# A change to a kernel

A Trainium2 kernel in raw Bass. Each change is traced through the code before it is run; then its result is given, and at the end why.

## The inputs

From the reference program:

~~~python
kernel_name = 'mk_adaln_attn_ffn_d1_seqx_r4_c42ec9'
~~~

The reference program's inputs, by name, type and shape:

~~~text
x: float32 [128, 64, 256]
cond_512: float32 [128, 128]
L0_cond_weight: float32 [256, 256]
L0_cond_bias: float32 [256]
L0_cond_affine_w: float32 [256, 128]
L0_cond_affine_b: float32 [256]
L0_attn_norm_g: float32 [256]
L0_attn_norm_b: float32 [256]
L0_attn_Wq: float32 [256, 1024]
L0_attn_Wkv: float32 [256, 2048]
L0_attn_q_scale: float32 [64]
L0_attn_k_scale: float32 [64]
L0_attn_null_kv: float32 [16, 4, 64]
L0_attn_Wout: float32 [1024, 256]
L0_cond2_k_aff_w: float32 [256, 128]
L0_cond2_k_aff_b: float32 [256]
L0_cond2_k_w: float32 [256, 256]
L0_cond2_k_b: float32 [256]
L0_cond2_o_aff_w: float32 [256, 128]
L0_cond2_o_aff_b: float32 [256]
L0_cond2_o_w: float32 [256, 256]
L0_cond2_o_b: float32 [256]
L0_ffn_signatures_raw: float32 [64, 256]
L0_ffn_knot_values: float32 [8]
L0_ffn_temperature: float32 [1]
L0_ffn_compress_w1: float32 [256, 64]
L0_ffn_compress_b1: float32 [64]
L0_ffn_compress_w2: float32 [64, 2]
L0_ffn_compress_b2: float32 [2]
L0_ffn_spline_w1: float32 [64, 2, 16]
L0_ffn_spline_b1: float32 [64, 16]
L0_ffn_spline_w2: float32 [64, 16, 1]
L0_ffn_spline_b2: float32 [64, 1]
L0_ffn_directions: float32 [64, 256]
L0_ffn_norm_gamma: float32 [256]
L0_ffn_norm_beta: float32 [256]
L0_ffn_output_scale: float32 [1]
~~~

## The kernel

This version passes the check below. Parts that the changes do not touch are left out, as marked.

~~~python
import concourse.bass as bass
from concourse import mybir
from contextlib import ExitStack
def adaln_attention_ffn(nc: bass.Bass, A: dict, out: bass.AP):
    f32, bf16 = mybir.dt.float32, mybir.dt.bfloat16
    ALU, ACT, AX = mybir.AluOpType, mybir.ActivationFunctionType, mybir.AxisListType.X
    NB, L, C = A["x"].shape
    P = 128
    BT = P // L
    T = NB * L // P
    CK = C // P
    H, DH = 16, 64
# ... lines 13 to 17 left out
    INNER = H * DH
# ... lines 19 to 21 left out
    QG = 4
    DP = 32
    NT, NC = 64, 8
    TPC = NT // NC
    KN = 8
    GRID = 16
    CH = 64
    NS = NC + NT
    GATH = 2 * GRID + GRID + GRID + 1 + C
# ... lines 31 to 33 left out
    with ctx:
        def sb(name, shape, dt=f32):
            return ctx.enter_context(nc.sbuf_tensor(name, shape, dt))
        sems = {}
        def S(name):
            if name not in sems:
                sems[name] = ctx.enter_context(nc.semaphore(name))
            return sems[name]
        def wait(eng, name, t, by=1):
            eng.wait_ge(S(name), (t + 1) * by)
        def wait_part(eng, name, t, k, of):
            eng.wait_ge(S(name), t * of + k)
        def wait_before(eng, name, t, back=1, by=1):
            if isinstance(t, int) and t < back:
                return
            eng.wait_ge(S(name), (t + 1 - back) * by)
        def wait_dma(eng, name, t, p):
            eng.wait_ge(S(name + "_even" * (not p) + "_odd" * p), (t - p) * 8 + 16)
        def wait_dma_before(eng, name, t, p):
            if isinstance(t, int) and t < 2:
                return
            eng.wait_ge(S(name + "_even" * (not p) + "_odd" * p), (t - p) * 8)
        def D(name, p):
            return S(name + "_even" * (not p) + "_odd" * p)
        ident = sb("ident", [P, P])
# ... lines 59 to 68 left out
        wsc = sb("wsc", [P, CK, NS + CH])
# ... lines 70 to 75 left out
        xin = sb("xin", [P, 2, C])
# ... lines 77 to 80 left out
        sq = sb("sq", [P, INNER])
        kn = sb("kn", [P, INNER])
        qn = sb("qn", [P, INNER])
# ... lines 84 to 88 left out
        on = sb("on", [P, INNER])
# ... lines 90 to 101 left out
        nrg = sb("nrg", [P, 2, H])
        rn = sb("rn", [P, 2, H])
        mhalf = sb("mhalf", [P, H])
        eps = sb("eps", [P, 1])
        pad = sb("pad", [P, 1])
# ... lines 107 to 110 left out
        x1 = sb("x1", [P, 2, C])
# ... lines 112 to 116 left out
        kT = sb("kT", [P, QG, P])
        E = sb("E", [P, QG, QG, P])
        ET = sb("ET", [P, QG, QG, P])
        mx2 = sb("mx2", [P, QG, QG])
# ... lines 121 to 133 stand in the diff
        pb = ctx.enter_context(nc.psum_tensor("pb", [P, 512], f32))
# ... lines 135 to 141 stand in the diff
            return dram[bass.ds(t, 1), :, :].rearrange(
                "o (g k) (h d) -> (o k h) g d", k=TG, h=H)
        def plain(dram, t):
            return dram[bass.ds(t, 1), :, :].rearrange("o p c -> (o p) c")
        def bc(ap, axis, n):
            u = ap.unsqueeze(axis)
            shape = list(u.shape)
            shape[axis] = n
            return u.broadcast_to(shape)
        def two(bank, lo):
            return bank[:, lo:lo + C].rearrange("p (k q) -> p k q", k=CK)
# ... lines 153 to 155 left out
        w2 = ET[:, :, :, :].rearrange("p a b c -> p (a b c)")[:, 0:3 * CK * C].rearrange(
# ... lines 157 to 173 left out
        dnw = oT[:, :, :].rearrange("p a b -> p (a b)")[:, 0:3 * CK * NB].rearrange(
# ... lines 175 to 181 stand in the diff
                sp.dma_start(dst, src).then_inc(S("weights"), 16)
                n[0] += 1
# ... lines 184 to 199 left out
            ld(wv[:, :, :], A["Wv"].rearrange("(k p) n -> p k n", p=P))
            ld(wout[:, :, :], A["L0_attn_Wout"].rearrange("(r p) n -> p r n", p=P))
# ... lines 202 to 442 stand in the diff
        block = ctx.enter_context(nc.Block())
        @block.sync
        def _(sp):
# ... lines 446 to 449 left out
            def step(i, p):
                if live(i, 4):
                    t = i - 4
                    wait(sp, "o2_done", t)
# ... lines 454 to 473 stand in the diff
                    sp.dma_start(plain(x1d, t), x1[:, 1 - p, :]).then_inc(D("x1_out", 1 - p), 16)
# ... lines 475 to 483 stand in the diff
            pe.wait_ge(S("weights"), 16 * LOADS)
# ... lines 485 to 516 left out
            def to_T(dst, src):
                for k in range(CK):
                    last = nc.tensor.transpose(dst[:, k, :], src[:, k * P:(k + 1) * P], ident[:, :])
                return last
# ... lines 521 to 534 left out
            yTsf = yTs[:, :, :, :].rearrange("p k b l -> p k (b l)")
# ... lines 536 to 543 stand in the diff
                    mm(pc[:, :], identb[:, :], offs, start=True, stop=False, skip_group_check=True)
                    for q in range(QG):
                        z = kT[g4 * DP:g4 * DP + DM, q, :]
                        last = mm(pc[:, q * P:(q + 1) * P], z, z, start=False, stop=(q == QG - 1),
                                  skip_group_check=True)
                    last.then_inc(S("gram"), 1)
                def e_T(g4):
# ... lines 551 to 555 left out
                    for q in range(QG):
                        last = nc.tensor.transpose(pc[:, q * P:(q + 1) * P], E[:, g4, q, :], ident[:, :])
                    last.then_inc(S("eT"), 1)
# ... lines 559 to 564 stand in the diff
                        wait_part(pe, "qT_done", i - 1, 1, 2)
                    to_T(two(pa[:, 0, :], 0), xin[:, p, :]).then_inc(S("xT"), 1)
                if o:
                    wait_part(pe, "et_done", to, QG, QG)
                    for q in range(QG):
                        for g4 in range(QG):
                            last = mm(pc[g4 * DP:(g4 + 1) * DP, q * P:(q + 1) * P],
# ... lines 572 to 577 stand in the diff
                    wait_before(pe, "x1_done", ta)
# ... lines 579 to 589 left out
                if a:
                    wait(pe, "xm_done", i)
# ... lines 592 to 598 stand in the diff
                    wait_dma(pe, "v2_in", tc, 1 - p)
# ... lines 600 to 650 left out
                if a:
                    wait(pe, "xnT_done", i)
                    for h in range(2):
                        wait_part(pe, "vbd_done", i, h + 1, 2)
# ... lines 655 to 666 stand in the diff
                if at_:
                    wait(pe, "on_done", ta)
# ... lines 669 to 692 left out
                if d:
# ... lines 694 to 700 stand in the diff
                    wait(pe, "qn_done", i)
                    four(pa[:, 0, :], qn, 0).then_inc(S("qT_mm"), 1)
                if c:
                    e_T(2)
                if a:
                    wait_part(pe, "kbd_done", i, 1, 2)
                    four(pa[:, 1, :], qn, 4).then_inc(S("qT_mm"), 1)
# ... lines 708 to 714 stand in the diff
            act.wait_ge(S("weights"), 16 * LOADS)
            act.wait_ge(S("style_mm"), 1)
            for m, col in enumerate((AB0, AB1, AB2)):
                for k in range(CK):
                    last = fn(sty[:, m, k, :], pa[:, m, k * NB:(k + 1) * NB], ACT.Identity,
                              bias=cols[:, col, k:k + 1], scale=(float(P) ** -0.5 if m == 0 else 1.0))
# ... lines 721 to 723 left out
            for m, w in enumerate((wc, wk2, wo2)):
                fn(w2[:, m, :, :], w[:, :, :], ACT.Square).then_inc(S("squares"), 1)
            act.wait_ge(S("demod_in"), 1)
            fn(drt, dsq, ACT.Sqrt).then_inc(S("demod_sqrt"), 1)
# ... lines 728 to 735 stand in the diff
                    fn(sq[:, cols_], pa[:, 2 - 2 * h, :], ACT.Square)
                    fn((kn if name == "k" else qn)[:, cols_], pa[:, 2 - 2 * h, :], ACT.Copy)\
# ... lines 738 to 751 left out
                def queries(h):
                    wait_part(act, "qT_mm", i, h + 1, 2)
                    fn(qT[:, 4 * h:4 * h + 4, :].rearrange("p r t -> p (r t)"), pa[:, h, :], ACT.Identity,
                       bias=0.0, scale=qks[:, 0:1]).then_inc(S("qT_done"), 1)
                def et(g4):
                    wait_part(act, "eT", tc, g4 + 1, QG)
                    fn(ET[:, g4, :, :].rearrange("p b c -> p (b c)"), pc[:, :], ACT.Copy)\
                        .then_inc(S("et_done"), 1)
                if a:
                    wait_before(act, "x1T", i, 2)
# ... lines 762 to 767 stand in the diff
                        .then_inc(S("kT_done"), 1)
                if a:
# ... lines 770 to 775 stand in the diff
                if c:
# ... lines 777 to 817 left out
                    et(0)
# ... lines 819 to 834 stand in the diff
            chain = [0]
            def link(ins):
                chain[0] += 1
                ins.then_inc(S("vector_chain"), 1)
                dve.wait_ge(S("vector_chain"), chain[0])
            for s in range(BT):
                v.memset(kbd[:, s, :, :], 0.0)
            for p in range(2):
# ... lines 843 to 848 stand in the diff
            dve.wait_ge(S("zeros"), 1)
# ... lines 850 to 854 left out
                        last = v.memset(vbd[rows, p, s, :, e, DH:V1], 1.0)
# ... lines 856 to 861 stand in the diff
            link(v.tensor_tensor(sg2, sg1, sig, ALU.subtract))
            link(v.tensor_tensor(wsc[:, :, NC:NS], sig, sg2, ALU.add))
# ... lines 864 to 894 left out
            v.tensor_scalar(qks[:, 0:1], qks[:, 0:1], 8.0, None, ALU.mult).then_inc(S("setup_dve"), 1)
            dve.wait_ge(S("setup_dve"), 1)
            def modulate(dst, src, table, t):
# ... lines 898 to 907 stand in the diff
                    v.tensor_reduce(mx2[:, g4, :], src, AX, ALU.max).then_inc(S("mix_max"), 1)
# ... lines 909 to 922 left out
                def unit(name, n, buf):
                    wait(dve, name + "_rsqrt", i)
                    z = buf[:, :].rearrange("p (h d) -> p h d", d=DH)
                    v.tensor_tensor(z, z, bc(rn[:, n, :], 2, DH), ALU.mult).then_inc(S(name + "n_done"), 1)
# ... lines 927 to 932 stand in the diff
                        .then_inc(S("av_done"), 1)
                if at_:
                    wait(dve, "sim_mm", ta)
# ... lines 936 to 979 left out
                if a:
                    wait(dve, "y_nat", i)
                    v.bn_stats(st6[:, :], pa[:, 1, 0:C]).then_inc(S("y_st6"), 1)
# ... lines 983 to 988 stand in the diff
                    wait(dve, "kxT_mm", tb)
                    modulate(kxd_, two(pb, C), dem[:, 1, :, :], tb).then_inc(S("kx_dem"), 1)
# ... lines 991 to 1014 left out
                if at_:
# ... lines 1016 to 1029 left out
                    v.tensor_tensor(on[:, 12 * DH:].rearrange("p (h d) -> p h d", d=DH), tail[:, :, 0:DH],
                                    bc(rden[:, 12:16], 2, DH), ALU.mult).then_inc(S("on_done"), 1)
                    v.tensor_tensor(pn[:, :, :], pnr[:, :, :], bc(rden[:, :], 2, NN), ALU.mult)\
# ... lines 1033 to 1038 stand in the diff
                if a:
# ... lines 1040 to 1042 left out
                if d:
                    wait(dve, "zT_mm", td)
                    modulate(zd, two(pb, C), dem[:, 2, :, :], td).then_inc(S("z_dem"), 1)
                    wait(dve, "z_dem", td)
                    v.tensor_tensor(zT[:, :, :], zd[:, :, :, :].rearrange("p k b l -> p k (b l)"),
# ... lines 1048 to 1053 stand in the diff
                    v.tensor_tensor(x1[:, 1 - p, :], ps[:, 2, 0:C], x1[:, 1 - p, :], ALU.add)\
                        .then_inc(S("x1_done"), 1)
# ... lines 1056 to 1069 stand in the diff
# ... lines 1070 to 1077 left out
# ... lines 1078 to 1094 stand in the diff
# ... lines 1095 to 1098 left out
    ar = {"x": a["x"], "condT": a["cond_512"].T}
# ... lines 1100 to 1105 left out
    ar["qk_scale"] = np.stack([np.tile(a["L0_attn_q_scale"], 2), np.tile(a["L0_attn_k_scale"], 2)], axis=1)
# ... lines 1107 to 1123 left out
    ar["alibi"] = np.concatenate([np.concatenate([z[:, :, :, :64].reshape(64, 8, 128), z[:, :, :, 64:].reshape(64, 8, 4)],
                                                 axis=2) for z in (table, table[:, :, ::-1])])
# ... lines 1126 to 1135 stand in the diff
                                 a["L0_ffn_spline_w2"].reshape(64, 16), a["L0_ffn_spline_b2"],
# ... lines 1137 to 1147 left out
~~~

## The check

Each version is built for the chip and then run in the instruction-level simulator with its race detector on. The run must end, and the outputs must be finite and agree with the reference within bounds. A version can fail by a data race, a semaphore race, a deadlock, NaN or inf, wrong values, a read of memory that it has not written, or a refusal by the build. The simulator fills memory that was never written with NaN and refuses most reads of bytes that still belong to an earlier tile. The race detector takes semaphore waits and drains, with what follows from them, as order. Queue order serves between TensorE's matmuls and transposes, except in the row-tile case below; on another engine it does not order a compute instruction's write after an earlier compute instruction's read, whatever the distance. It also counts as data races, when nothing orders them, two engines on one PSUM bank and 32-partition quadrant, reads included; two matmuls from different row tiles of one tiling mode into one bank and quadrant; and two Pool instructions in which different Q7 cores both read or both write the same 16 partitions, the cores being counted from each operand's start partition. A wait on an engine's compute instruction covers its earlier compute instructions. Most reads of SBUF or PSUM bytes last written under another tensor's name are refused, padding included.

## Change 1, to the kernel above

~~~diff
--- before.py
+++ after.py
@@ -121,13 +121,12 @@
         av = sb("av", [P, QG, P])
         rd2 = sb("rd2", [P, G])
         o2 = sb("o2", [P, G, DM])
-        on2 = sb("on2", [P, C])
+        on2 = sb("on2", [P, 2, C])
         om = sb("om", [P, CK, BT, L])
         zd = sb("zd", [P, CK, BT, L])
         zT = sb("zT", [P, CK, P])
-        zn = sb("zn", [P, C])
-        SC = sb("SC", [P, T, NS])
-        HPR = sb("HPR", [P, T, CH])
+        zn = sb("zn", [P, 2, C])
+        hT = sb("hT", [CH + 1, 2, P])
         pa = ctx.enter_context(nc.psum_tensor("pa", [P, 3, 512], f32))
         ps = ctx.enter_context(nc.psum_tensor("ps", [P, 3, 512], f32))
         pc = ctx.enter_context(nc.psum_tensor("pc", [P, 512], f32))
@@ -135,7 +134,6 @@
         x1d = nc.dram_tensor("x1d", [T, P, C], f32)
         kxdr = nc.dram_tensor("kxdr", [T, P, C], f32)
         odr = nc.dram_tensor("odr", [T, P, C], f32)
-        xfd = nc.dram_tensor("xfd", [T, P, C], f32)
         x_t = A["x"].rearrange("(t b) l c -> t (b l) c", b=BT)
         out_t = out.rearrange("(t b) l c -> t (b l) c", b=BT)
         def mixed(dram, t):
@@ -175,7 +173,7 @@
             "p (m k n) -> p m k n", m=3, k=CK)
         linear = ["L0_cond_weight", "L0_cond2_k_w", "L0_cond2_o_w"]
         affine = ["L0_cond_affine_w", "L0_cond2_k_aff_w", "L0_cond2_o_aff_w"]
-        LOADS = 30
+        LOADS = 32
         def load_all(sp):
             n = [0]
             def ld(dst, src):
@@ -202,241 +200,62 @@
             ld(wsc[:, :, NS:NS + CH], A["L0_ffn_compress_w1"].rearrange("(k p) n -> p k n", p=P))
             ld(ident[:, :], A["ident"])
             ld(coef[:, :], A["coef"])
+            ld(w2b[:, :], A["w2b"])
+            ld(b1[:, :], A["b1"])
             ld(gb[:, :, :], A["gb"])
             ld(gath[:, :], A["gath"])
             ld(offmask[:, :, :], A["offmask"])
             assert n[0] == LOADS, n[0]
-        coef = sb("coef", [P, 2 * CH + CH + 2 + KN + NC + 2])
+        coef = sb("coef", [P, 3 * KN + 2])
         gb = sb("gb", [P, 2, C])
         gath = sb("gath", [NT, GATH])
+        w2b = sb("w2b", [CH + 1, 2])
+        b1 = sb("b1", [CH, 1])
         CO = {}
         at = 0
-        for name, n in (("w2", 2 * CH), ("b1", CH), ("b2", 2), ("knots", KN), ("iota", NC), ("temp", 1),
-                        ("scale", 1)):
+        for name, n in (("knots", KN), ("behind", NC), ("steps", KN), ("temp", 1), ("scale", 1)):
             CO[name] = coef[:, at:at + n]
             at += n
         ninv = sb("ninv", [P, 2])
-        kdif = sb("kdif", [P, KN])
-        clo = sb("clo", [P, T, NC])
-        loc = sb("loc", [P, T, NC])
-        comp = sb("comp", [P, T, 2])
-        best = sb("best", [P, 2, T])
+        kk = sb("kk", [P, 2, KN - 1])
+        sc = sb("sc", [P, 2, NT])
+        cex = sb("cex", [P, 2, NC])
+        lsc = sb("lsc", [P, NC])
+        fl = sb("fl", [P, NC])
+        ge = sb("ge", [P, NC, KN - 2])
+        seg = sb("seg", [P, NC])
+        eq = sb("eq", [P, NC, KN - 1])
+        lr = sb("lr", [P, 2, NC, KN - 1])
+        lo_rise = sb("lo_rise", [P, 2, NC])
+        frac = sb("frac", [P, NC])
+        gate = sb("gate", [P, NC])
+        best = sb("best", [P, 2])
+        pick = sb("pick", [P, NC])
+        clo = sb("clo", [P, NC])
+        loc = sb("loc", [P, NC])
+        own = sb("own", [P, NC, TPC])
         oh = sb("oh", [P, 2, P])
-        ohT = sb("ohT", [NT, 2, P])
-        gs = sb("gs", [P, 2, GATH])
-        cc = sb("cc", [P, 2, 2])
-        hid = sb("hid", [P, 2, 2, GRID])
-        junk = sb("junk", [P, 2, GRID])
-        mag = sb("mag", [P, 2, 2])
-        yy = sb("yy", [P, 2, C])
-        ys6 = sb("ys6", [P, 2, 6])
-        ymv = sb("ymv", [P, 2, 2])
-        yve = sb("yve", [P, 2, 2])
-        yn = sb("yn", [P, 2, C])
+        ohT = sb("ohT", [NT, P])
+        comp = sb("comp", [P, 2, 2])
+        gs = sb("gs", [P, GATH])
+        hid = sb("hid", [P, 2, GRID])
+        junk = sb("junk", [P, GRID])
+        mag = sb("mag", [P, 2])
+        yy = sb("yy", [P, C])
+        ys6 = sb("ys6", [P, 6])
+        ymv = sb("ymv", [P, 2])
+        yve = sb("yve", [P, 2])
+        yn = sb("yn", [P, C])
+        xb = sb("xb", [P, 2, C])
         res = sb("res", [P, 2, C])
-        def tiles8(buf, part):
-            return buf[:, part * 512:(part + 1) * 512].rearrange("p (t c) -> p t c", c=NC)
-        score, knot_at, frac = tiles8(sq, 0), tiles8(sq, 1), tiles8(qn, 0)
-        low, rise, pick = tiles8(qn, 1), tiles8(on, 0), tiles8(on, 1)
-        local = tiles8(kn, 0)
-        TH = T // 2
-        prod = [z[:, :, :, :].rearrange("p a b c -> p (a b c)") for z in (E, ET)]
-        def final_loads(sp):
-            def back(t, p):
-                wait_before(sp, "res_done", t, 2)
-                wait_before(sp, "y_sum", t, 2)
-                sp.dma_start(xin[:, p, :], plain(x1d, t)).then_inc(D("x1_back", p), 16)
-                sp.dma_start(x1[:, p, :], plain(xfd, t)).then_inc(D("xf_back", p), 16)
-            def out_(t, p):
-                wait(sp, "res_done", t)
-                sp.dma_start(plain(out_t, t), res[:, p, :]).then_inc(D("out", p), 16)
-            back(0, 0)
-            back(1, 1)
-            out_(0, 0)
-            with sp.Fori(0, (T - 2) // 2) as n:
-                t = n * 2 + 2
-                back(t, 0)
-                out_(t - 1, 1)
-                back(t + 1, 1)
-                out_(t, 0)
-            out_(T - 1, 1)
-            for p in range(2):
-                sp.wait_ge(D("out", p), T * 8)
-            for name in ("kx_out", "o2_out"):
-                sp.wait_ge(S(name), T * 16)
-        def final_loop(eng, step):
-            step(0, 0)
-            step(1, 1)
-            with eng.Fori(0, (T - 2) // 2) as n:
-                t = n * 2 + 2
-                step(t, 0)
-                step(t + 1, 1)
-        def final_pe(pe):
-            def step(t, p):
-                wait(pe, "oh_done", t)
-                wait_before(pe, "ohT_done", t, 1)
-                nc.tensor.transpose(pa[:, p, 0:P], oh[:, p, :], ident[:, :]).then_inc(S("ohT_mm"), 1)
-                wait(pe, "ohT_done", t)
-                wait_before(pe, "gs_done", t, 2)
-                nc.tensor.matmul(ps[:, p, 0:GATH], ohT[:, p, :], gath[:, :], start=True, stop=True)\
-                    .then_inc(S("gathered"), 1)
-            final_loop(pe, step)
-        def final_act(act):
-            fn = nc.scalar.activation
-            act.wait_ge(S("temp_done"), 1)
-            act.wait_ge(S("scores_done"), T)
-            fn(score, SC[:, :, 0:NC], ACT.Exp, scale=ninv[:, 1:2]).then_inc(S("cluster_exp"), 1)
-            act.wait_ge(S("local_score"), 1)
-            fn(score, local, ACT.Exp, scale=ninv[:, 1:2]).then_inc(S("local_exp"), 1)
-            act.wait_ge(S("pre_bias"), 1)
-            fn(HPR[:, :, :], HPR[:, :, :], ACT.Gelu).then_inc(S("gelu_done"), 1)
-            act.wait_ge(S("comp_pre"), 1)
-            fn(comp[:, :, :], comp[:, :, :], ACT.Tanh).then_inc(S("comp_done"), 1)
-            def step(t, p):
-                wait(act, "ohT_mm", t)
-                wait_before(act, "gathered", t, 2)
-                fn(ohT[:, p, :], pa[0:NT, p, 0:P], ACT.Copy).then_inc(S("ohT_done"), 1)
-                wait(act, "gathered", t)
-                wait_before(act, "y_sum", t, 2)
-                fn(gs[:, p, :], ps[:, p, 0:GATH], ACT.Copy).then_inc(S("gs_done"), 1)
-            final_loop(act, step)
-        def final_dve(dve, link):
-            v = nc.vector
-            link(v.tensor_scalar(ninv[:, 0:1], CO["temp"], 1e-6, -1.0, ALU.add, ALU.mult))
-            v.reciprocal(ninv[:, 1:2], ninv[:, 0:1]).then_inc(S("temp_done"), 1)
-            link(v.tensor_tensor(kdif[:, 0:KN - 1], CO["knots"][:, 1:KN], CO["knots"][:, 0:KN - 1],
-                                 ALU.subtract))
-            def calibrate():
-                link(v.tensor_scalar(score, score, 1.0, None, ALU.add))
-                link(v.reciprocal(score, score))
-                link(v.tensor_scalar(score, score, float(KN - 1), None, ALU.mult))
-                link(v.tensor_scalar(knot_at, score, 1.0, None, ALU.is_ge))
-                for k in range(2, KN - 1):
-                    link(v.scalar_tensor_tensor(out=knot_at, in0=score, scalar=float(k), in1=knot_at,
-                                                op0=ALU.is_ge, op1=ALU.add))
-                link(v.tensor_tensor(frac, score, knot_at, ALU.subtract))
-                link(v.tensor_scalar(low, knot_at, 0.0, CO["knots"][:, 0:1], ALU.is_equal, ALU.mult))
-                link(v.tensor_scalar(rise, knot_at, 0.0, kdif[:, 0:1], ALU.is_equal, ALU.mult))
-                for k in range(1, KN - 1):
-                    for dst, val in ((low, CO["knots"]), (rise, kdif)):
-                        link(v.tensor_scalar(pick, knot_at, float(k), val[:, k:k + 1], ALU.is_equal, ALU.mult))
-                        link(v.tensor_tensor(dst, dst, pick, ALU.add))
-                link(v.tensor_tensor(frac, frac, rise, ALU.mult))
-                link(v.tensor_tensor(score, low, frac, ALU.add))
-            def first_best(dst):
-                link(v.tensor_reduce(best[:, 0, :], score, AX, ALU.max))
-                link(v.tensor_tensor(pick, score, bc(best[:, 0, :], 2, NC), ALU.is_equal))
-                link(v.tensor_tensor(pick, pick, bc(CO["iota"], 1, T), ALU.mult))
-                link(v.tensor_reduce(best[:, 1, :], pick, AX, ALU.min))
-                link(v.tensor_tensor(dst, bc(CO["iota"], 1, T), bc(best[:, 1, :], 2, NC), ALU.is_equal))
-            dve.wait_ge(S("cluster_exp"), 1)
-            calibrate()
-            first_best(clo[:, :, :])
-            for n in range(2):
-                t = slice(n * TH, (n + 1) * TH)
-                link(v.tensor_tensor(prod[n].rearrange("p (t c k) -> p t c k", c=NC, k=TPC),
-                                     SC[:, t, NC:NS].rearrange("p t (c k) -> p t c k", k=TPC),
-                                     bc(clo[:, t, :], 3, TPC), ALU.mult))
-                link(v.tensor_reduce(local[:, t, :], prod[n].rearrange("p (t c k) -> p t k c", c=NC, k=TPC),
-                                     AX, ALU.add))
-            v.tensor_tensor(HPR[:, :, :], HPR[:, :, :], bc(CO["b1"], 1, T), ALU.add).then_inc(S("pre_bias"), 1)
-            v.tensor_copy(local, local).then_inc(S("local_score"), 1)
-            dve.wait_ge(S("local_exp"), 1)
-            calibrate()
-            first_best(loc[:, :, :])
-            dve.wait_ge(S("gelu_done"), 1)
-            for n in range(2):
-                t = slice(n * TH, (n + 1) * TH)
-                for o in range(2):
-                    w = bc(CO["w2"][:, o * CH:(o + 1) * CH], 1, TH)
-                    buf = prod[o].rearrange("p (t n) -> p t n", n=CH)
-                    link(v.tensor_tensor(buf, HPR[:, t, :], w, ALU.mult))
-                    link(v.tensor_reduce(comp[:, t, o], buf, AX, ALU.add))
-            v.tensor_tensor(comp[:, :, :], comp[:, :, :], bc(CO["b2"], 1, T), ALU.add)\
-                .then_inc(S("comp_pre"), 1)
-            dve.wait_ge(S("comp_done"), 1)
-            def first(t, p):
-                wait_before(dve, "ohT_mm", t, 2)
-                one = lambda z: z[:, bass.ds(t, 1), :].rearrange("p o n -> p (o n)")
-                v.tensor_tensor(oh[:, p, 0:NT].rearrange("p (c k) -> p c k", k=TPC), bc(one(clo), 2, TPC),
-                                bc(one(loc), 1, NC), ALU.mult).then_inc(S("oh_done"), 1)
-                v.tensor_copy(cc[:, p, :], one(comp)).then_inc(S("cc_done"), 1)
-                wait(dve, "cc_done", t)
-                wait(dve, "gs_done", t)
-                G_ = gs[:, p, :]
-                v.scalar_tensor_tensor(out=hid[:, p, 0, :], in0=G_[:, 0:GRID], scalar=cc[:, p, 0:1],
-                                       in1=G_[:, 2 * GRID:3 * GRID], op0=ALU.mult, op1=ALU.add)\
-                    .then_inc(S("hid_0"), 1)
-                wait(dve, "hid_0", t)
-                v.scalar_tensor_tensor(out=hid[:, p, 1, :], in0=G_[:, GRID:2 * GRID], scalar=cc[:, p, 1:2],
-                                       in1=hid[:, p, 0, :], op0=ALU.mult, op1=ALU.add)\
-                    .then_inc(S("hid_1"), 1)
-                wait(dve, "hid_1", t)
-                v.scalar_tensor_tensor(out=junk[:, p, :], in0=hid[:, p, 1, :], scalar=0.0,
-                                       in1=G_[:, 3 * GRID:4 * GRID], op0=ALU.max, op1=ALU.mult,
-                                       accum_out=mag[:, p, 0:1]).then_inc(S("mag_sum"), 1)
-                wait(dve, "mag_sum", t)
-                v.tensor_scalar(mag[:, p, 1:2], mag[:, p, 0:1], G_[:, 4 * GRID:4 * GRID + 1], CO["scale"],
-                                ALU.add, ALU.mult).then_inc(S("mag_done"), 1)
-                wait(dve, "mag_done", t)
-                wait_dma(dve, "xf_back", t, p)
-                v.scalar_tensor_tensor(out=yy[:, p, :], in0=G_[:, 4 * GRID + 1:GATH], scalar=mag[:, p, 1:2],
-                                       in1=x1[:, p, :], op0=ALU.mult, op1=ALU.add).then_inc(S("y_sum"), 1)
-                wait(dve, "y_sum", t)
-                v.bn_stats(ys6[:, p, :], yy[:, p, :]).then_inc(S("y_stats"), 1)
-                wait(dve, "y_stats", t)
-                v.memset(pad[:, :], 0.0)
-                v.bn_aggr(ymv[:, p, :], ys6[:, p, :]).then_inc(S("y_moments"), 1)
-            def second(t, p):
-                wait(dve, "y_rsqrt", t)
-                wait_before(dve, "res_done", t, 2)
-                v.tensor_scalar(yn[:, p, :], yy[:, p, :], ymv[:, p, 0:1], yve[:, p, 1:2],
-                                ALU.subtract, ALU.mult).then_inc(S("yn_done"), 1)
-            first(0, 0)
-            first(1, 1)
-            second(0, 0)
-            with dve.Fori(0, (T - 2) // 2) as n:
-                t = n * 2 + 2
-                first(t, 0)
-                second(t - 1, 1)
-                first(t + 1, 1)
-                second(t, 0)
-            second(T - 1, 1)
-        def final_pool(pool):
-            g = nc.gpsimd
-            def rsqrt(t, p):
-                wait(pool, "y_moments", t)
-                g.tensor_tensor(yve[:, p, 0:1], ymv[:, p, 1:2], eps[:, :], ALU.add).then_inc(S("yve_0"), 1)
-                wait(pool, "yve_0", t)
-                g.tensor_tensor(yve[:, p, 1:2], yve[:, p, 0:1], mhalf[:, 0:1], ALU.pow)\
-                    .then_inc(S("y_rsqrt"), 1)
-            def scale(t, p):
-                wait_dma(pool, "x1_back", t, p)
-                wait_dma_before(pool, "out", t, p)
-                g.tensor_tensor(xin[:, p, :], xin[:, p, :], gb[:, 1, :], ALU.add).then_inc(S("x1_beta"), 1)
-                wait(pool, "yn_done", t)
-                g.tensor_tensor(yn[:, p, :], yn[:, p, :], gb[:, 0, :], ALU.mult).then_inc(S("yn_gamma"), 1)
-                wait(pool, "yn_gamma", t)
-                wait(pool, "x1_beta", t)
-                g.tensor_tensor(res[:, p, :], yn[:, p, :], xin[:, p, :], ALU.add).then_inc(S("res_done"), 1)
-            rsqrt(0, 0)
-            rsqrt(1, 1)
-            scale(0, 0)
-            with pool.Fori(0, (T - 2) // 2) as n:
-                t = n * 2 + 2
-                rsqrt(t, 0)
-                scale(t - 1, 1)
-                rsqrt(t + 1, 1)
-                scale(t, 0)
-            scale(T - 1, 1)
         def pipeline(eng, step):
-            first, last = 6, T - 2
+            first, last = 10, T - 2
             for i in range(first):
                 step(i, i % 2)
             with eng.Fori(0, (last - first) // 2) as n:
                 step(n * 2 + first, 0)
                 step(n * 2 + first + 1, 1)
-            for i in range(last, T + 5):
+            for i in range(last, T + 8):
                 step(i, i % 2)
         def live(i, behind):
             return not isinstance(i, int) or 0 <= i - behind < T
@@ -454,20 +273,22 @@
                     sp.dma_start(mixed(odr, t), o2[:, :, :]).then_inc(S("o2_out"), 16)
                 if live(i, -1):
                     x_load(i + 1, 1 - p)
+                if live(i, 8):
+                    wait(sp, "res_done", i - 8)
+                    sp.dma_start(plain(out_t, i - 8), res[:, p, :]).then_inc(D("out", p), 16)
+                if live(i, 6):
+                    wait_dma(sp, "x1_out", i - 6, p)
+                    sp.dma_start(xb[:, p, :], plain(x1d, i - 6)).then_inc(D("x1_back", p), 16)
+                if live(i, 4):
+                    t = i - 4
+                    wait(sp, "o2_out", t, 16)
+                    sp.dma_start(on2[:, p, :], plain(odr, t)).then_inc(D("on2_in", p), 16)
                 if live(i, 2):
                     t = i - 2
                     wait(sp, "kxn_done", t)
                     sp.dma_start(plain(kxdr, t), kxn[:, :]).then_inc(S("kx_out"), 16)
                     wait(sp, "kx_out", t, 16)
                     sp.dma_start(v2[:, p, :, 0:DM], mixed(kxdr, t)).then_inc(D("v2_in", p), 16)
-                if live(i, 5):
-                    t = i - 5
-                    wait(sp, "zn_done", t)
-                    sp.dma_start(plain(xfd, t), zn[:, :]).then_inc(S("xf_out"), 16)
-                if live(i, 4):
-                    t = i - 4
-                    wait(sp, "o2_out", t, 16)
-                    sp.dma_start(on2[:, :], plain(odr, t)).then_inc(S("on2_in"), 16)
                 if live(i, 1):
                     t = i - 1
                     wait(sp, "x1_done", t)
@@ -475,9 +296,7 @@
             x_load(0, 0)
             pipeline(sp, step)
             for p in range(2):
-                sp.wait_ge(D("x1_out", p), T * 8)
-            sp.wait_ge(S("xf_out"), T * 16)
-            final_loads(sp)
+                sp.wait_ge(D("out", p), T * 8)
         @block.tensor
         def _(pe):
             mm = nc.tensor.matmul
@@ -536,8 +355,8 @@
             wv4 = wv[:, :, :].rearrange("p k (r e d) -> p k r e d", r=HP, e=2)
             offs = offmask[:, :, :].rearrange("p a b -> p (a b)")
             def step(i, p):
-                ta, tb, tc, to, td = i - 1, i - 2, i - 3, i - 4, i - 5
-                a, at_, b, c, o, d = (live(i, n) for n in range(6))
+                ta, tb, tc, to, td, te, tf = (i - n for n in range(1, 8))
+                a, at_, b, c, o, d, e, f = (live(i, n) for n in range(8))
                 def gram(g4):
                     if g4:
                         wait_part(pe, "e_done", tc, g4, QG)
@@ -559,6 +378,16 @@
                 def out_half(r0):
                     for r in range(r0, r0 + 4):
                         mm(ps[:, 2, 0:C], oT[:, r, :], wout[:, r, :], start=(r == 0), stop=False)
+                if f:
+                    wait(pe, "oh_done", tf)
+                    if e:
+                        wait(pe, "hidden", te)
+                        wait(pe, "scores_done", te)
+                    if p == 1:
+                        wait(pe, "gelu_done", te)
+                        for u in range(2):
+                            mm(pb[:, C + 2 * u:C + 2 * u + 2], hT[:, u, :], w2b[:, :], start=True, stop=True)
+                    nc.tensor.transpose(pb[:, 0:P], oh[:, 1 - p, :], ident[:, :]).then_inc(S("ohT_mm"), 1)
                 if a:
                     wait_dma(pe, "x_in", i, p)
                     if not (isinstance(i, int) and i == 0):
@@ -572,6 +401,10 @@
                                       v2[:, p, q * QG + g4, :], ET[:, g4, q, :], start=True, stop=True,
                                       skip_group_check=True)
                     last.then_inc(S("av_mm"), 1)
+                if f:
+                    wait(pe, "ohT_done", tf)
+                    mm(pb[:, 0:GATH], ohT[:, :], gath[:, :], start=True, stop=True)\
+                        .then_inc(S("gathered"), 1)
                 if at_:
                     wait(pe, "kbd_done", ta, 2)
                     wait(pe, "qT_done", ta, 2)
@@ -592,7 +425,11 @@
                     wait_before(pe, "qT_done", i, 1, 2)
                     linear_T(two(pa[:, 1, :], 0), wc, xm).then_inc(S("yT_mm"), 1)
                 if b:
-                    wait_before(pe, "scores_done", tb, 4)
+                    if f:
+                        wait(pe, "gs_done", tf)
+                    elif e:
+                        wait(pe, "hidden", te)
+                        wait(pe, "scores_done", te)
                     wait(pe, "x1_done", tb)
                     to_T(two(pb, 0), x1[:, p, :]).then_inc(S("x1T"), 1)
                 if c:
@@ -655,12 +492,12 @@
                         project(pa[:, 2 - 2 * h, :], lambda k: xnT[:, k, :],
                                 lambda k: wq[:, k, h * 512:(h + 1) * 512]).then_inc(S("q_mm"), 1)
                 if d:
-                    wait(pe, "on2_in", td, 16)
+                    wait_dma(pe, "on2_in", td, 1 - p)
                     if b:
                         wait(pe, "kxn_done", tb)
-                    else:
-                        wait_before(pe, "scores_done", td)
-                    to_T(two(pb, 0), on2).then_inc(S("omT"), 1)
+                    elif f:
+                        wait(pe, "gs_done", tf)
+                    to_T(two(pb, 0), on2[:, 1 - p, :]).then_inc(S("omT"), 1)
                 if a:
                     wait(pe, "kn_done", i)
                     four(pa[:, 1, :], kn, 0).then_inc(S("kT_mm"), 1)
@@ -694,7 +531,10 @@
                     wait(pe, "zT_done", td)
                     from_T(two(pb, 0), zT).then_inc(S("zn_mm"), 1)
                     for k in range(CK):
-                        last = mm(pb[:, C:C + NS + CH], zT[:, k, :], wsc[:, k, :],
+                        mm(pb[:, C:C + NS], zT[:, k, :], wsc[:, k, 0:NS],
+                           start=(k == 0), stop=(k == CK - 1), skip_group_check=True)
+                    for k in range(CK):
+                        last = mm(pb[0:CH, C + P:C + 2 * P], wsc[:, k, NS:NS + CH], zT[:, k, :],
                                   start=(k == 0), stop=(k == CK - 1), skip_group_check=True)
                     last.then_inc(S("score_mm"), 1)
                 if a:
@@ -708,7 +548,6 @@
                 if c:
                     e_T(3)
             pipeline(pe, step)
-            final_pe(pe)
         @block.scalar
         def _(act):
             fn = nc.scalar.activation
@@ -728,8 +567,8 @@
             act.wait_ge(S("nullw_mm"), 1)
             fn(nullw[:, :], pb[0:H * NN, C:2 * C], ACT.Copy).then_inc(S("setup_act"), 1)
             def step(i, p):
-                ta, tb, tc, td = i - 1, i - 2, i - 3, i - 5
-                a, at_, b, c, o, d = (live(i, n) for n in range(6))
+                ta, tb, tc, td, te, tf = (i - n for n in (1, 2, 3, 5, 6, 7))
+                a, at_, b, c, o, d, e, f = (live(i, n) for n in range(8))
                 def raw(name, h):
                     wait_part(act, name + "_mm", i, h + 1, 2)
                     cols_ = slice(h * 512, (h + 1) * 512)
@@ -762,6 +601,16 @@
                     wait_dma_before(act, "x1_out", i, p)
                     wait(act, "xT", i)
                     fn(x1[:, p, :], xin[:, p, :], ACT.Copy).then_inc(S("x_copied"), 1)
+                if f:
+                    wait(act, "ohT_mm", tf)
+                    if p == 1:
+                        if e:
+                            wait_before(act, "y_sum", tf)
+                        fn(comp[:, :, :], pb[:, C:C + 4].rearrange("p (u o) -> p u o", u=2), ACT.Tanh)
+                    fn(ohT[:, :], pb[0:NT, 0:P], ACT.Copy).then_inc(S("ohT_done"), 1)
+                    wait(act, "gathered", tf)
+                    wait_before(act, "y_sum", tf)
+                    fn(gs[:, :], pb[:, 0:GATH], ACT.Copy).then_inc(S("gs_done"), 1)
                 if c:
                     wait(act, "mix_kT", tc)
                     fn(kT[:, :, :].rearrange("p a b -> p (a b)"), pc[:, :], ACT.Copy)\
@@ -770,6 +619,9 @@
                     wait_before(act, "q_norm", i)
                     raw("k", 0)
                     raw("k", 1)
+                if e:
+                    wait(act, "local_score", te)
+                    fn(lsc[:, :], lsc[:, :], ACT.Exp, scale=ninv[:, 1:2]).then_inc(S("local_exp"), 1)
                 if at_:
                     wait(act, "pr_sub", ta)
                     fn(pr[:, :, :], pr[:, :, :], ACT.Exp).then_inc(S("probs"), 1)
@@ -819,16 +671,22 @@
                 if d:
                     wait(act, "zn_mm", td)
                     wait(act, "score_mm", td)
-                    wait_before(act, "xf_out", td, 1, 16)
-                    fn(zn[:, :], pb[:, 0:C], ACT.Copy).then_inc(S("zn_done"), 1)
+                    wait_before(act, "y_sum", td, 2)
+                    fn(zn[:, 1 - p, :], pb[:, 0:C], ACT.Copy).then_inc(S("zn_done"), 1)
+                    fn(cex[:, 1 - p, :], pb[:, C:C + NC], ACT.Exp, scale=ninv[:, 1:2])\
+                        .then_inc(S("cluster_exp"), 1)
+                    fn(hT[0:CH, 1 - p, :], pb[0:CH, C + P:C + 2 * P], ACT.Identity, bias=b1[:, :])\
+                        .then_inc(S("hidden"), 1)
                 if a:
                     queries(0)
                 if c:
                     et(2)
                 if a:
                     queries(1)
+                if d and p == 0:
+                    wait(act, "hidden", td)
+                    fn(hT[0:CH, :, :], hT[0:CH, :, :], ACT.Gelu).then_inc(S("gelu_done"), 2)
             pipeline(act, step)
-            final_act(act)
         @block.vector
         def _(dve):
             v = nc.vector
@@ -843,6 +701,7 @@
                 v.memset(vbd[:, p, :, :, :, :], 0.0)
             v.memset(nvbd, 0.0)
             v.memset(oh[:, :, :], 0.0)
+            v.memset(hT[CH:CH + 1, :, :], 1.0)
             v.memset(mhalf[:, :], -0.5)
             v.memset(eps[:, :], LN_EPS)
             v.memset(v2[:, :, :, :], 0.0).then_inc(S("zeros"), 1)
@@ -856,6 +715,10 @@
             last.then_inc(S("ones"), 1)
             dve.wait_ge(S("weights"), 16 * LOADS)
             v.tensor_copy(identb[:, :], ident[:, :])
+            v.tensor_copy(kk[:, 0, :], CO["knots"][:, 0:KN - 1])
+            v.tensor_tensor(kk[:, 1, :], CO["knots"][:, 1:KN], CO["knots"][:, 0:KN - 1], ALU.subtract)
+            link(v.tensor_scalar(ninv[:, 0:1], CO["temp"], 1e-6, -1.0, ALU.add, ALU.mult))
+            v.reciprocal(ninv[:, 1:2], ninv[:, 0:1])
             v.tensor_scalar(sg1, sig, 0.3, None, ALU.is_gt)
             link(v.tensor_scalar(sg2, sig, -0.3, None, ALU.is_lt))
             link(v.tensor_tensor(sg1, sg1, sg2, ALU.subtract))
@@ -898,10 +761,87 @@
                 return v.tensor_tensor(
                     dst[:, :, :, :], src.rearrange("p k (b l) -> p k b l", b=BT),
                     bc(table[:, :, bass.ds(t * BT, BT)], 3, L), ALU.mult)
+            LINKS = 2 * (10 + 4) + 1
             by_pair = lambda z: z[:, :].rearrange("p (r e) -> p r e", e=2)
             def step(i, p):
-                ta, tb, tc, to, td = i - 1, i - 2, i - 3, i - 4, i - 5
-                a, at_, b, c, o, d = (live(i, n) for n in range(6))
+                ta, tb, tc, to, td, te, tf = (i - n for n in range(1, 8))
+                a, at_, b, c, o, d, e, f = (live(i, n) for n in range(8))
+                links = [0]
+                def route(ins):
+                    links[0] += 1
+                    ins.then_inc(S("routing_chain"), 1)
+                    wait_part(dve, "routing_chain", te, links[0], LINKS)
+                def calibrate(e_):
+                    route(v.tensor_scalar(fl[:, :], e_, 1.0, None, ALU.add))
+                    route(v.reciprocal(fl[:, :], fl[:, :]))
+                    route(v.tensor_scalar(fl[:, :], fl[:, :], float(KN - 1), None, ALU.mult))
+                    route(v.tensor_tensor(ge[:, :, :], bc(fl[:, :], 2, KN - 2),
+                                          bc(CO["steps"][:, 1:KN - 1], 1, NC), ALU.is_ge))
+                    route(v.tensor_reduce(seg[:, :], ge[:, :, :], AX, ALU.add))
+                    v.tensor_tensor(frac[:, :], fl[:, :], seg[:, :], ALU.subtract)
+                    route(v.tensor_tensor(eq[:, :, :], bc(seg[:, :], 2, KN - 1),
+                                          bc(CO["steps"][:, 0:KN - 1], 1, NC), ALU.is_equal))
+                    for n in range(2):
+                        ins = v.tensor_tensor(lr[:, n, :, :], eq[:, :, :], bc(kk[:, n, :], 1, NC), ALU.mult)
+                    route(ins)
+                    route(v.tensor_reduce(lo_rise[:, :, :], lr[:, :, :, :], AX, ALU.add))
+                    route(v.tensor_tensor(frac[:, :], frac[:, :], lo_rise[:, 1, :], ALU.mult))
+                    route(v.tensor_tensor(gate[:, :], lo_rise[:, 0, :], frac[:, :], ALU.add))
+                def first_best(dst):
+                    route(v.tensor_reduce(best[:, 0:1], gate[:, :], AX, ALU.max))
+                    route(v.scalar_tensor_tensor(out=pick[:, :], in0=gate[:, :], scalar=best[:, 0:1],
+                                                 in1=CO["behind"], op0=ALU.is_equal, op1=ALU.mult))
+                    route(v.tensor_reduce(best[:, 1:2], pick[:, :], AX, ALU.min))
+                    route(v.tensor_scalar(dst, CO["behind"], best[:, 1:2], None, ALU.is_equal))
+                def choose_cluster():
+                    wait(dve, "cluster_exp", te)
+                    calibrate(cex[:, p, :])
+                    first_best(clo[:, :])
+                    wait(dve, "scores_done", te)
+                    route(v.tensor_tensor(own[:, :, :], sc[:, p, :].rearrange("p (c k) -> p c k", k=TPC),
+                                          bc(clo[:, :], 2, TPC), ALU.mult))
+                    v.tensor_reduce(lsc[:, :], own[:, :, :].rearrange("p c k -> p k c"), AX, ALU.add)\
+                        .then_inc(S("local_score"), 1)
+                def choose_tile():
+                    wait(dve, "local_exp", te)
+                    calibrate(lsc[:, :])
+                    first_best(loc[:, :])
+                    assert links[0] == LINKS
+                    wait_before(dve, "ohT_mm", te, 2)
+                    v.tensor_tensor(oh[:, p, 0:NT].rearrange("p (c k) -> p c k", k=TPC),
+                                    bc(clo[:, :], 2, TPC), bc(loc[:, :], 1, NC), ALU.mult)\
+                        .then_inc(S("oh_done"), 1)
+                def spline():
+                    wait(dve, "gs_done", tf)
+                    v.scalar_tensor_tensor(out=hid[:, 0, :], in0=gs[:, 0:GRID], scalar=comp[:, 1 - p, 0:1],
+                                           in1=gs[:, 2 * GRID:3 * GRID], op0=ALU.mult, op1=ALU.add)\
+                        .then_inc(S("hid_0"), 1)
+                    wait(dve, "hid_0", tf)
+                    v.scalar_tensor_tensor(out=hid[:, 1, :], in0=gs[:, GRID:2 * GRID],
+                                           scalar=comp[:, 1 - p, 1:2], in1=hid[:, 0, :],
+                                           op0=ALU.mult, op1=ALU.add).then_inc(S("hid_1"), 1)
+                    wait(dve, "hid_1", tf)
+                    v.scalar_tensor_tensor(out=junk[:, :], in0=hid[:, 1, :], scalar=0.0,
+                                           in1=gs[:, 3 * GRID:4 * GRID], op0=ALU.max, op1=ALU.mult,
+                                           accum_out=mag[:, 0:1]).then_inc(S("mag_sum"), 1)
+                    wait(dve, "mag_sum", tf)
+                    v.tensor_scalar(mag[:, 1:2], mag[:, 0:1], gs[:, 4 * GRID:4 * GRID + 1], CO["scale"],
+                                    ALU.add, ALU.mult).then_inc(S("mag_done"), 1)
+                    wait(dve, "mag_done", tf)
+                    v.scalar_tensor_tensor(out=yy[:, :], in0=gs[:, 4 * GRID + 1:GATH], scalar=mag[:, 1:2],
+                                           in1=zn[:, 1 - p, :], op0=ALU.mult, op1=ALU.add)\
+                        .then_inc(S("y_sum"), 1)
+                def moments():
+                    wait(dve, "y_sum", tf)
+                    v.bn_stats(ys6[:, :], yy[:, :]).then_inc(S("y_stats"), 1)
+                    wait(dve, "y_stats", tf)
+                    v.memset(pad[:, :], 0.0)
+                    v.bn_aggr(ymv[:, :], ys6[:, :]).then_inc(S("y_moments"), 1)
+                def normalise():
+                    wait(dve, "y_rsqrt", tf)
+                    wait_before(dve, "res_done", tf)
+                    v.tensor_scalar(yn[:, :], yy[:, :], ymv[:, 0:1], yve[:, 1:2],
+                                    ALU.subtract, ALU.mult).then_inc(S("yn_done"), 1)
                 def soften(g4):
                     wait_part(dve, "gram", tc, g4 + 1, QG)
                     src = pc[:, :].rearrange("p (q n) -> p q n", n=P)
@@ -927,6 +867,8 @@
                 if a:
                     wait(dve, "xT", i)
                     modulate(xm, two(pa[:, 0, :], 0), sty[:, 0, :, :], i).then_inc(S("xm_done"), 1)
+                if e:
+                    choose_cluster()
                 if o:
                     wait(dve, "av_mm", to)
                     v.tensor_copy(av[:, :, :].rearrange("p a b -> p (a b)"), pc[:, :])\
@@ -983,6 +925,8 @@
                     wait(dve, "y_st6", i)
                     v.memset(pad[:, :], 0.0)
                     v.bn_aggr(mv[:, :], st6[:, :]).then_inc(S("y_mv"), 1)
+                if e:
+                    choose_tile()
                 if c:
                     soften(0)
                 if b:
@@ -1033,6 +977,9 @@
                         .then_inc(S("pn_done"), 1)
                 if c:
                     soften(2)
+                if f:
+                    spline()
+                    moments()
                 if d:
                     wait(dve, "omT", td)
                     modulate(om, two(pb, 0), sty[:, 2, :, :], td).then_inc(S("om_done"), 1)
@@ -1048,6 +995,8 @@
                                     bc(cols[:, OB, :], 2, P), ALU.add).then_inc(S("zT_done"), 1)
                 if a:
                     unit("q", 0, qn)
+                if f:
+                    normalise()
                 if at_:
                     wait(dve, "out_mm", ta)
                     wait(dve, "x_copied", ta)
@@ -1056,14 +1005,11 @@
                 if c:
                     et(1)
                 if d:
-                    wait(dve, "zn_done", td)
-                    v.tensor_copy(SC[:, bass.ds(td, 1), :].rearrange("p o n -> p (o n)"), pb[:, C:C + NS])
-                    v.tensor_copy(HPR[:, bass.ds(td, 1), :].rearrange("p o n -> p (o n)"),
-                                  pb[:, C + NS:C + NS + CH]).then_inc(S("scores_done"), 1)
+                    wait(dve, "hidden", td)
+                    v.tensor_copy(sc[:, 1 - p, :], pb[:, C + NC:C + NS]).then_inc(S("scores_done"), 1)
                 if c:
                     et(3)
             pipeline(dve, step)
-            final_dve(dve, link)
         @block.gpsimd
         def _(pool):
             g = nc.gpsimd
@@ -1078,17 +1024,37 @@
             g.memset(ve[:, :], 0.0).then_inc(S("setup_pool"), 1)
             pool.wait_ge(S("setup_pool"), 1)
             def step(i, p):
+                tf = i - 7
+                def powers(name, n):
+                    wait(pool, name + "_guard", i)
+                    g.tensor_tensor(rn[:, n, :], nrg[:, n, :], mhalf[:, :], ALU.pow)\
+                        .then_inc(S(name + "_rsqrt"), 1)
                 if live(i, 0):
                     wait(pool, "y_mv", i)
                     g.tensor_tensor(ve[:, :], mv[:, 1:2], eps[:, :], ALU.add).then_inc(S("y_var"), 1)
                     wait(pool, "y_var", i)
                     g.tensor_tensor(rs[:, :], ve[:, :], mhalf[:, 0:1], ALU.pow).then_inc(S("y_rstd"), 1)
-                    for n, name in ((1, "k"), (0, "q")):
-                        wait(pool, name + "_guard", i)
-                        g.tensor_tensor(rn[:, n, :], nrg[:, n, :], mhalf[:, :], ALU.pow)\
-                            .then_inc(S(name + "_rsqrt"), 1)
+                    powers("k", 1)
+                if live(i, 7):
+                    wait_dma(pool, "x1_back", tf, 1 - p)
+                    g.tensor_tensor(xb[:, 1 - p, :], xb[:, 1 - p, :], gb[:, 1, :], ALU.add)\
+                        .then_inc(S("x1_beta"), 1)
+                    wait(pool, "y_moments", tf)
+                    g.tensor_tensor(yve[:, 0:1], ymv[:, 1:2], eps[:, :], ALU.add).then_inc(S("yve_0"), 1)
+                    wait(pool, "yve_0", tf)
+                    g.tensor_tensor(yve[:, 1:2], yve[:, 0:1], mhalf[:, 0:1], ALU.pow)\
+                        .then_inc(S("y_rsqrt"), 1)
+                if live(i, 0):
+                    powers("q", 0)
+                if live(i, 7):
+                    wait(pool, "yn_done", tf)
+                    g.tensor_tensor(yn[:, :], yn[:, :], gb[:, 0, :], ALU.mult).then_inc(S("yn_gamma"), 1)
+                    wait(pool, "yn_gamma", tf)
+                    wait(pool, "x1_beta", tf)
+                    wait_dma_before(pool, "out", tf, 1 - p)
+                    g.tensor_tensor(res[:, 1 - p, :], yn[:, :], xb[:, 1 - p, :], ALU.add)\
+                        .then_inc(S("res_done"), 1)
             pipeline(pool, step)
-            final_pool(pool)
 _OUT = ((128, 64, 256), "float32")
 def kernel(**inputs):
     import numpy as np
@@ -1126,10 +1092,11 @@
     import ml_dtypes
     own = np.arange(128)[:, None] // 16 == np.arange(128)[None, :] // 16
     ar["offmask"] = np.repeat(np.where(own, 0.0, -1e30).astype(ml_dtypes.bfloat16)[:, None, :], 4, axis=1)
-    row_of = np.concatenate([a["L0_ffn_compress_w2"].T.reshape(-1), a["L0_ffn_compress_b1"],
-                             a["L0_ffn_compress_b2"], a["L0_ffn_knot_values"],
-                             np.arange(8, dtype=np.float32) - 8, a["L0_ffn_temperature"],
+    row_of = np.concatenate([a["L0_ffn_knot_values"], np.arange(8, dtype=np.float32) - 8,
+                             np.arange(8, dtype=np.float32), a["L0_ffn_temperature"],
                              a["L0_ffn_output_scale"]])
+    ar["w2b"] = np.concatenate([a["L0_ffn_compress_w2"], a["L0_ffn_compress_b2"][None, :]])
+    ar["b1"] = a["L0_ffn_compress_b1"].reshape(64, 1)
     ar["coef"] = np.repeat(row_of[None, :], 128, axis=0)
     ar["gb"] = np.repeat(np.stack([a["L0_ffn_norm_gamma"], a["L0_ffn_norm_beta"]])[None], 128, axis=0)
     ar["gath"] = np.concatenate([a["L0_ffn_spline_w1"].reshape(64, 32), a["L0_ffn_spline_b1"],
~~~

### Trace

1. The hunks, in order.
 - Buffers: `on2` and `zn` get two slots. `SC`, `HPR` and `xfd` go; `hT [65,2,128]` comes.
 - `LOADS` goes 30 to 32, with `w2b` and `b1`. `coef` shrinks to 26 columns.
 - The separate final phase goes. `pipeline` now has first 10 and tail to `T + 8`.
 - SP: loads of `xb` and `on2` by parity, store of `res` at lag 8.
 - PE: an `f` block on `pb` (comp matmuls, `ohT_mm`, `gathered`), new `pb` waits, and the hidden layer written to `pb[0:64, 384:512]`.
 - ACT: `comp`, `ohT`, `gs`, `lsc`, `cex`, `hT`, `Gelu`.
 - DVE: routing at lag 6, spline at lag 7, `sc`.
 - Pool: rsqrt and result at lag 7.
 - Host: `coef`, `w2b`, `b1`.

2. Shapes and loads. 30 + 2 = 32 matches the assert. `coef` is 8+8+8+1+1 = 26, in the order of `row_of`. T = 128·64/128 = 64. The loop covers i = 10..61, and the tail runs 62..71. Lag 8 at 71 gives tile 63. In the loop i−8 ≥ 2 and i+1 ≤ 62, so `live` returning True is right. SBUF use falls.

3. Is the chain count right? `calibrate` routes add, reciprocal, mult, ge, reduce, eq, lr, reduce, frac, gate: 10. `first_best` routes 4, `own` 1. 2·14+1 = 29 = `LINKS`. The unrouted `frac` and first `lr` are covered by the next routed instruction. Tile 0 ends at 29 and tile 1 waits from 30, so no gap opens.

4. Hidden pair. ACT writes `hT[0:CH, 1 - p]` for td = i−5: i=5 gives slot 0, tile 0; i=6 gives slot 1, tile 1. At i=6, p=0, Gelu runs on both slots after `hidden` ≥ 2 and adds 2. At i=7, p=1, PE waits `gelu_done` ≥ te+1 = 2. Middle: i=21, te=15, waits 16; Gelu at i=20 has td=15, the eighth pair, total 16. Last: i=69, te=63, waits 64, given at i=68. Slot 0 is rewritten at i=7 only after `score_mm`, which follows PE's reads. Row 64 is the DVE memset of 1.0 and multiplies `b2`; the memset precedes `oh_done`. `comp[:, 0]` serves tile i−7 at odd i, `comp[:, 1]` the next at even i; the rewrite waits `y_sum` of tf−1. The data agree.

5. Layout in `pb`: zn 0:256, scores 256:328, hidden 384:512. The hidden group's `start` clears only bits, as the Trainium skill's PSUM page states, and the score group is already finished. GATH = 321 overwrites comp columns 256:260 only after `ohT_done`, whose instruction follows the comp copy on ACT.

6. Who frees `pb` before each PE write? At f with e live, `hidden` te and `scores_done` te. At i=6 (e, not f) the b branch waits the same two. For i ≥ 7, b waits `gs_done` tf. At i=66..68, d without b takes `elif f` and waits `gs_done`. DVE reads `pb` for `sc` only after `hidden`, so ACT and DVE do not share the bank at once.

7. Hard case: i=70, f live, e dead, p=0. PE waits only `oh_done` 63 before `transpose(pb[:, 0:P])`. Is ACT's `gs` copy of tile 62 at i=69 done? `oh_done` 63 follows DVE's wait for `local_exp` 63, and ACT issues that exp after its f block of step 69. A wait on it covers `gs_done` 62. Transitively ordered; the race suspected here does not exist.

8. Two-slot buffers. `cex` and `zn` slots at td were last read for tile td−2 = i−7; ACT waits `y_sum` ≥ td−1, and the `cex` read precedes that `y_sum`. `sc` for te sits in slot p, written as 1−p one step before. `oh` slot p waits `ohT_mm` of te−2. `gs` waits `y_sum` tf−1. `ohT` is rewritten after `ohT_mm` tf, which covers the earlier `gathered`. `yve` is rewritten after Pool passed `yn_done` tf−1; `yn` waits `res_done` tf−1. `clo` and `yy` are rewritten after DVE waits on later DVE instructions.

9. DMA. `xb[:, p]` for i−6 overwrites tile i−8 after `res_done` i−8. For `x1_out`, could later DMAs on one semaphore meet an earlier wait? ACT's `wait_dma_before` holds the copy of t until t−2 landed, and `x1_done` needs `x_copied`, so at most one is in flight per parity. `out` is likewise gated by Pool. `on2` t overwrites t−2; `o2_done` of i−4 is expected from DVE in step i, after its `omT` wait of step i−1. Its producing line is left out. The final `out` count is 32·16 = 512 = T·8.

10. Circular waits. In step i DVE issues `choose_cluster` needing `cluster_exp` from step i−1. ACT then needs `k_mm` before `local_exp`. Could `k_mm` need DVE work after `choose_tile`? The printed `xnT_done` wait on PE is placed after the region where k must be projected, so k does not depend on the normalised y; the exact line is left out. SP supplies `on2_in` i−5 and `x1_back` i−7 in step i−1. Pool: k power, then `y_moments`, then q power; DVE runs `moments` before `unit("q")`, and `normalise` after it. No cycle is visible.

11. Arithmetic and operands. Segment count uses steps 1..6 and selection 0..6. `behind` is −8..−1, so min picks the first best. `lsc` sums over clusters. Pool touches only SBUF. `then_inc(..., 2)` on an ACT instruction is unusual: the Trainium skill's overview says compute semaphores step by 1. The wait at each pair end is consistent with 2, but acceptance by the build is the open point.

12. Weighing: the riskiest new access is the `pb` transpose at i=70, closed by `local_exp` standing behind the `gs` copy on ACT. The remaining doubts are the increment of 2 and the left-out lines. No printed line shows a fault, so a pass is forecast.

Verdict before the run: it passes the check (chance of passing: 77 in 100).

### Result

The version deadlocked.

~~~text
DeadlockException: Deadlock detected!
simulate(): machine quiescent with 19 timeline(s) still parked — deadlock:
  core 0 I-145: parked on SemWait { wait: SyncWait { sync_type: semaphore, id: 111, ant_name: Some("o2_done"), wait_mode: sem_ge_imm, wait_value: Some(4), wait_reg: None }, receive_overhead_ns: 0 }
  core 0 I-1595: parked on SemWait { wait: SyncWait { sync_type: semaphore, id: 186, ant_name: Some("ohT_done"), wait_mode: sem_ge_imm, wait_value: Some(1), wait_reg: None }, receive_overhead_ns: 29 }
  core 0 I-4162: parked on SemWait { wait: SyncWait { sync_type: semaphore, id: 160, ant_name: Some("x1T"), wait_mode: sem_ge_imm, wait_value: Some(6), wait_reg: None }, receive_overhead_ns: 4 }
  core 0 I-5662: parked on SemWait { wait: SyncWait { sync_type: semaphore, id: 150, ant_name: Some("sim_mm"), wait_mode: sem_ge_imm, wait_value: Some(7), wait_reg: None }, receive_overhead_ns: 7 }
  core 0 I-7926: parked on SemWait { wait: SyncWait { sync_type: semaphore, id: 209, ant_name: Some("y_mv"), wait_mode: sem_ge_imm, wait_value: Some(8), wait_reg: None }, receive_overhead_ns: 35 }
[cut]
~~~

## Trying a fix

The uncut lines show a ring in step 7. `ohT_done` at 1 is PE's wait for tile 0, ahead of `gathered`. `x1T` at 6 is ACT's `wait_before(act, "x1T", i, 2)`: 7 + 1 - 2 = 6. PE's sixth `x1T` serves tile 5, in the b block of step 7, behind `wait(pe, "ohT_done", tf)` and `gs_done`. ACT makes `ohT_done` and `gs_done` only in its new f block, placed behind the `x1T` wait. Placing that block there set the deadlock off. `o2_done` 4, `sim_mm` 7 and `y_mv` 8 likely starve behind it. ACT has to serve tile i-7 before waiting for `x1T`. Moving PE's x1 transpose earlier instead would overwrite `pb` while the gather still needs it. No second printed wait has this slip.

~~~diff
--- before.py
+++ after.py
@@ -597,9 +597,4 @@
                     fn(ET[:, g4, :, :].rearrange("p b c -> p (b c)"), pc[:, :], ACT.Copy)\
                         .then_inc(S("et_done"), 1)
-                if a:
-                    wait_before(act, "x1T", i, 2)
-                    wait_dma_before(act, "x1_out", i, p)
-                    wait(act, "xT", i)
-                    fn(x1[:, p, :], xin[:, p, :], ACT.Copy).then_inc(S("x_copied"), 1)
                 if f:
                     wait(act, "ohT_mm", tf)
@@ -612,4 +607,9 @@
                     wait_before(act, "y_sum", tf)
                     fn(gs[:, :], pb[:, 0:GATH], ACT.Copy).then_inc(S("gs_done"), 1)
+                if a:
+                    wait_before(act, "x1T", i, 2)
+                    wait_dma_before(act, "x1_out", i, p)
+                    wait(act, "xT", i)
+                    fn(x1[:, p, :], xin[:, p, :], ACT.Copy).then_inc(S("x_copied"), 1)
                 if c:
                     wait(act, "mix_kT", tc)
~~~

ACT's f block needs `ohT_mm` and `gathered` from PE's part of step i before the b block, and `y_sum` of step i-1, so the ring opens. The `x1` copy keeps all three waits, and its readers come later: DVE takes `x_copied` one step on. The order behind `local_exp` also stays. No count or space changes. The risk is a fault past step 7 that the deadlock hid, in `pb` sharing or in the left-out lines; a pass is more likely. Chance of passing: 80 in 100.

The patched version passed the check.

The run confirms that the deadlock is gone and that no further fault shows in this check; the patched version was not run on a chip. The patch cures the fault and keeps every wait. It gives up the early `x1` copy, which ACT now issues after the `gs` copy. Whether the copy could also stand one block later, behind the `kT` copy, turns partly on left-out lines. That nothing else would do is not shown.

## Why change 1 failed

The rule comes from the code and the Trainium skill's PSUM page: a parked wait holds the later instructions of its in-order queue, and ScalarE is strict FIFO. TensorE pulls only LDWEIGHTS ahead. Before the change, PE's wait on ACT's one-hot copy stood in `final_pe`, after the pipeline, so PE reached each step's `x1` transpose without it. A chip would likely hang as well (not run).

The trace in hindsight. Step 10 went wrong. It walked DVE, SP and Pool for circular waits and closed with "No cycle is visible", without setting ACT's printed step order beside PE's. It never evaluated `wait_before(act, "x1T", i, 2)`; of the waits in that block, step 9 named only the one on `x1_out`. Step 12 repeated the error with "No printed line shows a fault": both waits and both increments of the cycle are printed.

Step 7 used ACT's queue order correctly for data at i = 70, but did not ask what held that queue at i = 7. Step 11's doubt about `then_inc(S("gelu_done"), 2)` is not a fault for this check: the build produced a program that ran, and the patched version keeps the line and passes.

To carry over. When a change merges a later phase into a pipeline step, list every engine's waits and increments in issue order for the first step where the new block is live, and for the steps where other blocks start or stop. Look for a cycle through two or more engines, and include old waits that are met only by another engine's work of that same step.
